# A change to a kernel

A Trainium2 kernel in raw Bass. Each change is traced through the code before it is run; then its result is given, and at the end why.

## The inputs

The reference program's inputs, by name, type and shape:

~~~text
x: float32 [3125, 256]
src: int32 [50000]
dst: int32 [50000]
edge_weight: float32 [50000]
edge_weight_n2: float32 [50000]
L0_gnn_W1: float32 [4, 64, 256]
L0_gnn_a1: float32 [4, 128]
L0_gnn_W2: float32 [256, 256]
L0_gnn_a2: float32 [512]
L1_gnn_gamma: float32 [256]
L1_gnn_beta: float32 [256]
L1_gnn_W_in: float32 [256, 256]
L1_gnn_b_in: float32 [256]
L1_gnn_W_out: float32 [256, 256]
L1_gnn_b_out: float32 [256]
L1_gnn_W_x2i: float32 [512, 512]
L1_gnn_b_x2i: float32 [512]
L1_gnn_W_h2h: float32 [256, 512]
~~~

## The kernel

This version passes the check below. Parts that the changes do not touch are left out, as marked.

~~~python
import concourse.bass as bass
from concourse import mybir
from contextlib import ExitStack, contextmanager
F32, I32, BF16, U32 = mybir.dt.float32, mybir.dt.int32, mybir.dt.bfloat16, mybir.dt.uint32
ALU, ACT, AX = mybir.AluOpType, mybir.ActivationFunctionType, mybir.AxisListType
N, D, E = 3125, 256, 50000
HEADS, HID = 4, 64
TN = 125
NT = N // TN
CH = 128
SH = 14
EC = 392
EP = EC * CH
IQ, IP = 4, 104
NI = IQ * IP
G = 8
NG = NI // G
RB = 16
RING = 8
# ... lines 20 to 25 left out
class Chain:
    def __init__(self, eng, sem):
        self.eng, self.sem, self.done, self.here, self.turn, self.per = eng, sem, 0, 0, None, 0
    def step(self, ins):
        ins.then_inc(self.sem, 1)
        self.here += 1
    def wait(self, back=0):
        n = self.done + self.here - back
        self.eng.wait_ge(self.sem, n if self.turn is None else self.turn * self.per + n)
# ... lines 35 to 44 left out
        self.turn, self.done, self.here = None, self.done + turns * per, 0
class Flow:
    def __init__(self, hbuf, res, s_tr, s_h, s_zc, s_w):
        self.hbuf, self.res, self.s_tr, self.s_h, self.s_zc, self.s_w = hbuf, res, s_tr, s_h, s_zc, s_w
@contextmanager
def turns_of(eng, turns, chain=None, per=0):
# ... lines 51 to 53 left out
    else:
        with chain.loop(turns, per) as i:
            yield i
def alternate(eng, count, step, chain=None, per=0):
    with turns_of(eng, count // 2, chain, 2 * per) as i:
        step(i * 2, 0, i)
        step(i * 2 + 1, 1, i)
    if count % 2:
        step(count - 1, 0, count // 2)
def skewed(eng, count, ahead, behind, chain=None, per=0):
    ahead(0, 0, 0)
    pairs = (count - 1) // 2 - 1
    with turns_of(eng, pairs, chain, 2 * per) as i:
        ahead(i * 2 + 1, 1, i)
        behind(i * 2, 0, i)
        ahead(i * 2 + 2, 0, i + 1)
        behind(i * 2 + 1, 1, i)
    for n in range(2 * pairs, count):
        if n + 1 < count:
            ahead(n + 1, (n + 1) % 2, (n + 1) // 2)
        behind(n, n % 2, n // 2)
def build(nc, x, src, dst, edge_weight, edge_weight_n2, W1, a1, W2, a2, gamma, beta,
          W_in, b_in, W_out, b_out, W_x2i, b_x2i, W_h2h, out):
    ctx = ExitStack()
    with ctx:
        held = []
        def sem(name):
            held.append(nc.alloc_semaphore(name=name))
            return held[-1]
        def end_stage():
            with nc.Block() as block:
                @block.gpsimd
                def _(pool):
                    nc.clear_and_free_semaphores(held)
            held.clear()
        def fence(block, name, engines=("sync", "scalar", "tensor", "vector")):
            s_here = sem(name)
            for which in engines:
                def program(eng):
                    eng.drain().then_inc(s_here, 1)
                    eng.wait_ge(s_here, len(engines))
                {"sync": block.sync, "scalar": block.scalar, "tensor": block.tensor,
                 "vector": block.vector, "gpsimd": block.gpsimd}[which](program)
        def sb(name, shape, dt=F32, scope=ctx):
            return scope.enter_context(nc.sbuf_tensor(name, shape, dt))
        def dram(name, shape, dt=F32):
            return nc.dram_tensor(name, shape, dt, kind="Internal").ap()
        rec_half = dram("rec_half", (EP, 4))
        rec_src = dram("rec_src", (EP, 4))
# ... lines 103 to 108 left out
        fin_tab, fout_tab = dram("fin_tab", (N, D)), dram("fout_tab", (N, D))
        bank = [ctx.enter_context(nc.psum_tensor(f"bank{i}", [128, 512], F32)) for i in range(8)]
# ... lines 111 to 113 left out
        ident = sb("ident", [128, 128])
        below = sb("below", [128, 128])
        ones = sb("ones", [128, 128])
        eps = sb("eps", [128, 1])
        KD = D // 128
        x_sb = sb("x_sb", [TN, NT, D])
        x_flat = x_sb[:].rearrange("p t d -> p (t d)")
        acc = sb("acc", [TN, NT * (D + HEADS)])
        w_aug = [sb(f"w_aug{i}", [128, KD, D + 2 * HEADS]) for i in range(2)]
        cnt_s = sb("cnt_s", [128, NT])
        cnt_d = sb("cnt_d", [128, NT])
        place_i = sb("place_i", [128, EC], I32)
        rec_s = sb("rec_s", [128, EC, 4])
# ... lines 127 to 131 left out
                    "weight": sb(name + "_weight", [128, NI]), "tiles": sb(name + "_tiles", [1, NI], I32)}
        it_s, it_d = item_arrays("src"), item_arrays("dst")
# ... lines 134 to 145 left out
        w_all = sb("w_all", [128, NI * HEADS])
        def scatter(name, pool, rec, to, first, last, ready=None):
# ... lines 148 to 185 left out
        def rank(name, tmp):
            digit, equal, run, place, tot, cnt, incl, off = tmp
            s_tot, s_sum, s_turn = sem(name + "_tot"), sem(name + "_sum"), sem(name + "_turn")
            def vector(dve, c, rec, low, buckets):
# ... lines 190 to 202 left out
                def count(b, i):
                    c.step(v.tensor_tensor_scan(run[:, i, :], equal[:, i, :], equal[:, i, :], off[:, bass.ds(b, 1)], ALU.add, ALU.bypass))
                def take(i):
                    c.step(v.copy_predicated(place[:], equal[:, i, :].bitcast(U32), run[:, i, :]))
# ... lines 207 to 234 left out
        with ExitStack() as scope:
# ... lines 236 to 251 left out
            s_iota, s_const, s_x, s_pad, s_in, s_c = (sem(k) for k in ("iota", "const", "in_x", "pad", "in_edges", "order_c"))
# ... lines 253 to 288 left out
                def _(pool):
                    for t, pattern, per in ((part, [[0, 1]], 1), (col, [[1, 128]], 0), (item_no, [[1, IQ]], IQ)):
                        nc.gpsimd.iota(t[:], pattern, base=0, channel_multiplier=per,
                                       allow_small_or_imprecise_dtypes=True).then_inc(s_iota, 1)
# ... lines 293 to 350 left out
                def _(act):
                    act.wait_ge(s_wt, 2)
                    for i, heads in enumerate((HEADS, 1)):
                        for k in range(KD):
                            nc.scalar.activation(w_aug[i][:, k, 0:D], bank[2 + 3 * i + k][:, 0:D], ACT.Copy)
                            nc.scalar.activation(w_aug[i][:, k, D:D + 2 * heads], bank[4 + 3 * i][:, k * 2 * heads:(k + 1) * 2 * heads], ACT.Copy)
# ... lines 357 to 376 left out
                def _(pe):
                    flag = pe.value_load(disorder[0:1, 0:1], min_val=0, max_val=1)
                    with pe.If(flag != 0):
                        for i in range(2):
                            passes[i][1](pe, TN if i == 0 else NT)
                @block.gpsimd
                def _(pool):
                    flag = pool.value_load(disorder[0:1, 0:1], min_val=0, max_val=1)
                    with pool.If(flag != 0):
                        for i in range(2):
                            pool.wait_ge(s_pl, i + 1)
                            scatter(f"sort{i}", pool, rec_u, rec_dst if i else rec_half, 0, EC // (2 * SH))
                            pool.sem_inc(s_sc, 1)
                @block.sync
                def _(sp):
                    flag = sp.value_load(disorder[0:1, 0:1], min_val=0, max_val=1)
                    with sp.If(flag != 0):
                        sp.wait_ge(s_sc, 1)
                        sp.dma_start(rec_u[:], rec_half.rearrange("(p j) f -> p j f", p=128)).then_inc(s_re, 16)
                        sp.wait_ge(s_re, 16)
            end_stage()
        def items(block, scope, name, which, recs, counts, it, attention):
            t25 = [sb(f"{name}_b{i}", [128, NT], F32, scope) for i in range(8)]
            start, end, sc, ec, n, ib, dl, tmp = t25
# ... lines 401 to 406 left out
            rows = sb(name + "_rows", [IP, IQ, CH * 4], F32, scope)
# ... lines 408 to 416 left out
            s_c, s_j, s_rows, s_t, s_tl, s_rw, s_tr, s_ed, s_b = (sem(name + k) for k in (
# ... lines 418 to 421 left out
            def _(dve):
# ... lines 423 to 461 left out
                if attention:
                    k2 = rows[:].rearrange("p q (s f) -> p (q s) f", f=4)[:, :, 0]
                    L = IQ * CH
# ... lines 465 to 485 left out
            def _(pool):
                pool.wait_ge(s_j, 1)
                for q in range(IQ):
                    nc.gpsimd.indirect_dma_start(rows[:, q, :], None, recs.rearrange("(c s) f -> c (s f)", s=CH),
                                                 bass.IndirectOffsetOnAxis(ap=jcol_i[:, q:q + 1], axis=0)).then_inc(s_rows, 16)
# ... lines 491 to 509 left out
            def _(pe):
                pe.wait_ge(s_rw, 1)
                for b, t in enumerate((loc, oth, wg, hi)):
                    for q in range(IQ):
                        nc.tensor.transpose(bank[b][:, q * IP:(q + 1) * IP], t[:, q, :], ident[0:IP, 0:IP])
                pe.drain().then_inc(s_tr, 1)
        def row_stats(block, name):
            s_c, s_v, s_q = sem(name + "_c"), sem(name + "_v"), sem(name + "_q")
# ... lines 518 to 535 left out
            def _(act):
                act.wait_ge(s_v, 1)
                nc.scalar.activation(rstd[:], rstd[:], ACT.Sqrt, bias=eps[0:TN, :]).then_inc(s_q, 1)
        def project(block, scope, name, srcs, weights, bias, width, func, finish, store, prepare=None, act_ahead=None):
            K = KD * srcs
            s_h, s_tr, s_ht, s_z, s_zc, s_c = (sem(name + k) for k in ("_h", "_tr", "_ht", "_z", "_zc", "_c"))
            s_w = [sem(name + f"_w{b}") for b in range(2)]
            hbuf = sb(name + "_hbuf", [TN, 2, K * 128], F32, scope)
            h_t = sb(name + "_h_t", [128, 2, K, TN], F32, scope)
            res = sb(name + "_res", [TN, 2, width], F32, scope)
            nb = (K + 3) // 4
            flow = Flow(hbuf=hbuf, res=res, s_tr=s_tr, s_h=s_h, s_zc=s_zc, s_w=s_w)
            def product(b):
                return bank[4 + b][0:TN, 0:width]
            @block.vector
            def _(dve):
                dve.sem_inc(s_h, 2)
                prepare(dve, Chain(dve, s_c), flow)
            @block.tensor
            def _(pe):
                pe.sem_inc(s_tr, 2)
                pe.sem_inc(s_z, 2)
                def ahead(n, b, r):
                    pe.wait_ge(s_h, n + 3)
                    pe.wait_ge(s_ht, n + 1)
                    for k in range(K):
                        last = nc.tensor.transpose(bank[2 * b + k // 4][:, (k % 4) * TN:(k % 4 + 1) * TN],
                                                   hbuf[:, b, k * 128:(k + 1) * 128], ident[0:TN, 0:TN])
                    last.then_inc(s_tr, 1)
                def behind(n, b, r):
                    pe.wait_ge(s_ht, n + 3)
                    pe.wait_ge(s_zc, n + 1)
                    for k in range(K):
# ... lines 569 to 575 stand in the diff
            def _(act):
                act.sem_inc(s_ht, 2)
                act.sem_inc(s_zc, 2)
                if act_ahead is not None:
                    act_ahead(act, 0, 0)
                def ahead(n, b, r):
                    if act_ahead is not None:
                        act_ahead(act, n + 1, 1 - b)
                    act.wait_ge(s_tr, n + 3)
                    act.wait_ge(s_z, n + 1)
                    for k in range(nb):
                        m = min(4, K - 4 * k)
                        last = nc.scalar.activation(h_t[:, b, 4 * k:4 * k + m, :],
                                                    bank[2 * b + k][:, 0:m * TN].rearrange("p (k n) -> p k n", k=m), func)
                    last.then_inc(s_ht, 1)
                def behind(n, b, r):
                    act.wait_ge(s_z, n + 3)
                    act.wait_ge(s_w[b], r * 16 + 16)
                    finish(act, n, product(b), res[:, b, :]).then_inc(s_zc, 1)
                skewed(act, NT, ahead, behind)
            @block.sync
            def _(sp):
                for b in range(2):
                    sp.sem_inc(s_w[b], 16)
                alternate(sp, NT, lambda n, b, r: store(sp, n, b, flow))
                for b in range(2):
                    sp.wait_ge(s_w[b], 16 + 16 * ((NT + 1 - b) // 2))
# ... lines 603 to 609 left out
        def table_store(table):
            def store(sp, n, b, flow):
                sp.wait_ge(flow.s_zc, n + 3)
                sp.dma_start(table[bass.ds(n * TN, TN), :], flow.res[:, b, 0:D]).then_inc(flow.s_w[b], 16)
            return store
        def split_tables(block, name, heads):
            s_c = sem(name)
# ... lines 617 to 626 left out
        def edge_softmax(block, scope, name, H):
            s_lo, s_l, s_sum, s_c = (sem(name + k) for k in ("_sel", "_look", "_sum", "_c"))
# ... lines 629 to 634 left out
            prod = sb(name + "_prod", [128, G, H, NT], F32, scope)
# ... lines 636 to 643 left out
            def _(sp):
                sp.sem_inc(s_lo, 2)
                def step(n, b, r):
                    sp.wait_ge(s_lo, n + 1)
                    sp.dma_start(rows_l[:, b, :], rows_of(row_local, n)).then_inc(s_r[b], 16)
                    sp.dma_start(rows_o[:, b, :], rows_of(row_other, n)).then_inc(s_r[b], 16)
                alternate(sp, NG, step)
# ... lines 651 to 679 left out
            def _(pe):
                pe.sem_inc(s_l, 2)
                def step(n, b, r):
# ... lines 683 to 692 left out
                    for k in range(G):
                        last = nc.tensor.matmul(bank[4 + b][:, k * 3 * H:(k + 1) * 3 * H], sel_l[0:TN, b, k * CH:(k + 1) * CH],
# ... lines 695 to 698 left out
            L = IQ * CH
# ... lines 700 to 702 left out
            res = sb(name + "_res", [IP, H, L], F32, scope)
# ... lines 704 to 737 left out
            def _(act):
                act.wait_ge(s_1, 1)
                for h in range(H):
                    nc.scalar.activation(e_t[:, h, :], bank[h][0:IP, :], ACT.Copy)
                act.drain().then_inc(s_2, 1)
            @block.vector
            def _(dve):
# ... lines 745 to 752 left out
                dve.drain().then_inc(s_3, 1)
# ... lines 754 to 760 left out
                dve.drain().then_inc(s_5, 1)
# ... lines 762 to 768 left out
                dve.drain().then_inc(s_7, 1)
                dve.wait_ge(s_8, 1)
                for h in range(H):
                    c(v.tensor_tensor(e_all[:, h, :].rearrange("e (p q) -> e q p", q=IQ),
                                      e_all[:, h, :].rearrange("e (p q) -> e q p", q=IQ),
                                      bank[h][:, 0:NI].rearrange("e (q p) -> e q p", q=IQ), ALU.subtract))
            fence(block, name + "_f2")
# ... lines 776 to 787 stand in the diff
                rows = sb(name + "_rowb", [128, RB, D + 1], F32, scope)
# ... lines 789 to 794 stand in the diff
                        def turn(i, begin=False):
                            for g in range(IXB):
                                pool.wait_ge(s_ix, i * IXB + (g + 1))
                                pool.sem_inc(s_turn, 1)
                                for k in range(g * G, (g + 1) * G):
                                    if k % 4 == 0 and not (begin and k < RB):
                                        used = i * UN + (k + 4 - RB)
                                        if heads == 1:
                                            pool.wait_ge(s_mm, used + RING)
                                        else:
                                            pool.wait_ge(s_use, used)
                                            pool.wait_ge(s_half, used)
                                        pool.sem_inc(s_turn, 1)
                                    nc.gpsimd.indirect_dma_start(rows[:, k % RB, 0:D], None, table,
                                                                 bass.IndirectOffsetOnAxis(ap=ix[:, k:k + 1], axis=0)).then_inc(s_g[k % RB], 16)
# ... lines 810 to 813 left out
                    def _(act):
                        def indices(i, g, begin=False):
                            if not begin:
                                act.wait_ge(s_mm, (i - 1) * UN + ((g + 1) * G + RING))
                            nc.scalar.activation(ix[:, g * G:(g + 1) * G], it["index"][:, bass.ds((i * IXB + g) * G, G)], ACT.Copy).then_inc(s_ix, 1)
                        def scale(n, k, r):
                            act.wait_ge(s_g[k], r * 16 + 16)
                            act.wait_ge(s_mm, n + 1)
                            for h in range(HH):
                                last = nc.scalar.activation(scaled[:, k % RING, h * HID:(h + 1) * HID], rows[:, k, h * HID:(h + 1) * HID],
                                                            ACT.Copy, scale=w_all[:, bass.ds(n * HEADS + h, 1)])
                            last.then_inc(s_half, 1)
# ... lines 826 to 834 stand in the diff
                            with act.Fori(0, NI // UN - 1) as i:
                                for g in range(IXB):
                                    for k in range(g * G, (g + 1) * G):
                                        scale(i * UN + k, k % RB, i * (UN // RB) + k // RB)
                                    if g >= 1:
                                        indices(i + 1, g - 1)
                                indices(i + 1, IXB - 1)
                            i = NI // UN - 1
                            for k in range(UN):
                                scale(i * UN + k, k % RB, i * (UN // RB) + k // RB)
                    @block.vector
                    def _(dve):
                        nc.vector.memset(into, 0.0)
                        nc.vector.memset(rows[:, :, D:D + 1], 1.0)
# ... lines 849 to 855 stand in the diff
                            if heads == 1:
                                nc.vector.tensor_scalar(o, col[:, 0:TN], it["local"][:, bass.ds(n, 1)],
                                                        weight[:, bass.ds(n, 1)], ALU.is_equal, ALU.mult).then_inc(s_sel, 1)
                            else:
                                nc.vector.tensor_scalar(o, col[:, 0:TN], it["local"][:, bass.ds(n, 1)],
                                                        None, ALU.is_equal).then_inc(s_sel, 1)
                                dve.wait_ge(s_g[k], r * 16 + 16)
                                wv = w_all[:, bass.ds(n * HEADS + HH, HEADS - HH)]
                                nc.vector.tensor_tensor(scaled[:, k % RING, HH * HID:].rearrange("e (h o) -> e h o", o=HID),
                                                        rows[:, k, HH * HID:D].rearrange("e (h o) -> e h o", o=HID),
                                                        wv.unsqueeze(2).to_broadcast([128, HEADS - HH, HID]), ALU.mult).then_inc(s_use, 1)
                        def tiles_of(n):
                            return nc.values_load_multi_w_load_instructions(
                                it["tiles"][0:1, bass.ds(n, RB)], engines=[mybir.EngineType.DVE], min_val=0, max_val=NT - 1,
# ... lines 870 to 878 stand in the diff
                        with dve.Fori(0, turns - 1) as i:
                            tiles = tiles_of(i * RB)
                            for k in range(RB):
                                make(i * RB + (k + LEAD), (k + LEAD) % RB, i + (k + LEAD) // RB)
                                add(i * RB + k, k, tiles[k])
                        at = (turns - 1) * RB
                        tiles = tiles_of(at)
                        for k in range(RB):
                            if k + LEAD < RB:
                                make(at + k + LEAD, k + LEAD, turns - 1)
# ... lines 889 to 911 stand in the diff
                nc.vector.tensor_scalar(flow.hbuf[:, b, :], x_flat[:, bass.ds(n * D, D)], mean[:, bass.ds(n, 1)], rstd[:, bass.ds(n, 1)],
                                        ALU.subtract, ALU.mult).then_inc(flow.s_h, 1)
            alternate(dve, NT, step)
        with ExitStack() as scope:
            with nc.Block() as block:
                with ExitStack() as inner:
                    items(block, inner, "id", 1, rec_dst, cnt_d, it_d, True)
                @block.gpsimd
                def _(pool):
                    scatter("sc1", pool, rec_s, rec_src, 0, part1)
# ... lines 922 to 933 left out
        W = D + HEADS
        aggregate("ag1", z_tab, it_d, W, acc[:], heads=HEADS)
        with ExitStack() as scope:
# ... lines 937 to 941 left out
            def prep_elu(dve, c, flow):
# ... lines 943 to 945 left out
                def ahead(n, b, r):
# ... lines 947 to 952 left out
                def behind(n, b, r):
                    dve.wait_ge(flow.s_tr, n + 1)
                    dve.wait_ge(s_ex, n + 1)
                    c.wait(0 if isinstance(n, int) and n == NT - 1 else 2)
                    v.tensor_tensor(flow.hbuf[:, b, :], up[:, b, :], ex[:, b, :], ALU.add).then_inc(flow.s_h, 1)
# ... lines 958 to 963 left out
            with nc.Block() as block:
                @block.gpsimd
                def _(pool):
                    scatter("sc2", pool, rec_s, rec_src, part1, part2)
                with ExitStack() as inner:
                    project(block, inner, "pr2", 1, w_aug[1], None, D + 2, ACT.Copy, attention_finish(1), table_store(z2_tab),
                            prepare=prep_elu, act_ahead=exp_step)
# ... lines 971 to 976 left out
        W_ = D + 1
        aggregate("ag2", z2_tab, it_d, W_, acc[:, 0:NT * W_], weight=w_all)
        hb = sb("hb", [TN, NT, D])
        hb_flat = hb[:].rearrange("p t d -> p (t d)")
        a_out = sb("a_out", [TN, NT * D])
        sq = a_out[:].rearrange("p (t d) -> p t d", d=D)
# ... lines 983 to 995 stand in the diff
                               (vec[:, 1, :], beta.rearrange("(o d) -> o d", o=1).to_broadcast([TN, D])),
                               (w_io[:, :, 0:D], W_in.rearrange("(k p) n -> p k n", p=128)),
# ... lines 998 to 1008 stand in the diff
                a3 = acc[:, 0:NT * W_].rearrange("p (t w) -> p t w", w=W_)
                c(nc.vector.tensor_scalar(spread[:], a3[:, :, D], 1e-30, None, ALU.max))
                c(nc.vector.reciprocal(spread[:], spread[:]))
                c(nc.vector.tensor_tensor(a3[:, :, 0:D], a3[:, :, 0:D], spread[:].unsqueeze(2).to_broadcast([TN, NT, D]), ALU.mult))
                c(nc.vector.tensor_tensor(x_sb[:], x_sb[:], a3[:, :, 0:D], ALU.add))
            row_stats(block, "st2")
            @block.vector
            def _(dve):
# ... lines 1017 to 1024 left out
                c(v.tensor_scalar(hb[:], hb[:], 0.0, None, ALU.max))
                dve.drain().then_inc(s_v, 1)
                dve.wait_ge(s_p, 1)
                c(v.tensor_scalar(vec[:, 2, :], bank[0][0:TN, 0:D], 1.0 / N, None, ALU.mult))
                c(v.tensor_tensor(hb[:], hb[:], tall(2), ALU.subtract))
                c(v.tensor_tensor(sq, hb[:], hb[:], ALU.mult))
                dve.drain().then_inc(s_v, 1)
# ... lines 1032 to 1040 stand in the diff
            @block.scalar
            def _(act):
                act.wait_ge(s_v, 3)
                nc.scalar.activation(vec[:, 3, :], vec[:, 3, :], ACT.Sqrt, bias=eps[0:TN, :]).then_inc(s_q, 1)
            @block.tensor
            def _(pe):
                for i, (t, s) in enumerate(((hb[:], s_p), (sq, s_p2))):
                    pe.wait_ge(s_v, i + 1)
                    for k in range(NT):
                        last = nc.tensor.matmul(bank[i][0:TN, 0:D], ones[0:TN, 0:TN], t[:, k, :], start=(k == 0), stop=(k == NT - 1))
                    last.then_inc(s, 1)
            fence(block, "f7")
            def prep_copy(dve, c, flow):
                def step(n, b, r):
                    dve.wait_ge(flow.s_tr, n + 1)
                    nc.vector.tensor_copy(flow.hbuf[:, b, :], hb_flat[:, bass.ds(n * D, D)]).then_inc(flow.s_h, 1)
                alternate(dve, NT, step)
            def io_finish(act, n, product, res):
                return nc.scalar.activation(res, product, ACT.Copy)
            s_w2 = sem("fout_w")
            def io_store(sp, n, b, flow):
                sp.wait_ge(flow.s_zc, n + 3)
                sp.dma_start(fout_tab[bass.ds(n * TN, TN), :], flow.res[:, b, D:2 * D]).then_inc(s_w2, 16)
                sp.wait_ge(s_w2, n * 16 + 16)
                sp.dma_start(fin_tab[bass.ds(n * TN, TN), :], flow.res[:, b, 0:D]).then_inc(flow.s_w[b], 16)
# ... lines 1066 to 1104 stand in the diff
        "L1_gnn_W_x2i", "L1_gnn_b_x2i", "L1_gnn_W_h2h"]
def kernel(**inputs):
    import numpy as np
    import concourse.bacc as bacc
    from concourse.bass_utils import run_bass_kernel_spmd
    nc = bacc.Bacc("TRN2", target_bir_lowering=False, num_devices=1)
    arrays, args = {}, []
# ... lines 1112 to 1119 left out
~~~

## The check

Each version is built for the chip and then run in the instruction-level simulator with its race detector on. The run must end, and the outputs must be finite and agree with the reference within bounds. A version can fail by a data race, a semaphore race, a deadlock, NaN or inf, wrong values, a read of memory that it has not written, or a refusal by the build. The simulator fills memory that was never written with NaN and refuses most reads of bytes that still belong to an earlier tile.

## Change 1, to the kernel above

~~~diff
--- before.py
+++ after.py
@@ -569,7 +569,7 @@
                         last = nc.tensor.matmul(product(b), h_t[:, b, k, :], weights[:, k, 0:width],
                                                 start=(k == 0), stop=(k == K - 1 and bias is None))
                     if bias is not None:
-                        last = nc.tensor.matmul(product(b), ones[0:1, 0:TN], bias[:], start=False, stop=True)
+                        last = nc.tensor.matmul(product(b), ones16[:], bias, start=False, stop=True)
                     last.then_inc(s_z, 1)
                 skewed(pe, NT, ahead, behind)
             @block.scalar
@@ -776,12 +776,13 @@
             @block.scalar
             def _(act):
                 nc.scalar.activation(w_all[:, 0:NI * H].rearrange("e (n h) -> e h n", h=H), e_all[:], ACT.Exp)
-        def aggregate(name, table, it, W, into, weight=None, heads=1):
+        def aggregate(name, table, it, W, into, weight=None, heads=1, beside=None):
             s_g = [sem(name + f"_g{k}") for k in range(RB)]
             s_ix, s_half, s_use, s_sel, s_mm, s_add, s_z, s_turn = (
                 sem(name + k) for k in ("_ix", "_half", "_use", "_sel", "_mm", "_add", "_z", "_turn"))
             IXB = 4
             UN = IXB * G
+            BANKS = RING if beside is None else RING // 2
             HH = heads // 2
             with ExitStack() as scope:
                 ix = sb(name + "_ixb", [128, UN], I32, scope)
@@ -789,6 +790,7 @@
                 sel = sb(name + "_selb", [128, RING, TN], F32, scope)
                 scaled = sb(name + "_scl", [128, RING, D], F32, scope) if heads > 1 else None
                 with nc.Block() as block:
+                    other = None if beside is None else beside(block, scope)
                     @block.gpsimd
                     def _(pool):
                         pool.wait_ge(s_z, 1)
@@ -826,9 +828,33 @@
                         if heads == 1:
                             for g in range(IXB):
                                 indices(0, g, True)
-                            with act.Fori(1, NI // UN) as i:
-                                for g in range(IXB):
-                                    indices(i, g)
+                            if beside is None:
+                                with act.Fori(1, NI // UN) as i:
+                                    for g in range(IXB):
+                                        indices(i, g)
+                            else:
+                                other.free(act)
+                                def with_tiles(i, begin=False):
+                                    m = (i - 1) * 2
+                                    indices(i, 0)
+                                    if not begin:
+                                        other.take(act, m - 1, 1, i - 2)
+                                    other.bring(act, m)
+                                    indices(i, 1)
+                                    other.turned(act, m)
+                                    indices(i, 2)
+                                    other.take(act, m, 0, i - 1)
+                                    other.bring(act, m + 1)
+                                    indices(i, 3)
+                                    other.turned(act, m + 1)
+                                with_tiles(1, True)
+                                with act.Fori(2, NI // UN) as i:
+                                    with_tiles(i)
+                                m = 2 * (NI // UN - 1)
+                                other.bring(act, m)
+                                other.take(act, m - 1, 1, m // 2 - 1)
+                                other.turned(act, m)
+                                other.take(act, m, 0, m // 2)
                         else:
                             for g in range(IXB):
                                 indices(0, g, True)
@@ -849,7 +875,7 @@
                         dve.drain().then_inc(s_z, 1)
                         dve.wait_ge(s_z, 1)
                         dve.sem_inc(s_mm, RING)
-                        dve.sem_inc(s_add, RING)
+                        dve.sem_inc(s_add, BANKS)
                         def make(n, k, r):
                             dve.wait_ge(s_mm, n + 1)
                             o = sel[:, k % RING, :]
@@ -870,9 +896,9 @@
                                 skip_runtime_bounds_check_because="the items' tiles are sums of at most NT marks, less one")[1]
                         def add(n, k, t):
                             dve.wait_ge(s_mm, n + (1 + RING))
-                            dve.wait_ge(s_add, n + RING)
+                            dve.wait_ge(s_add, n + BANKS)
                             o = into[:, bass.ds(t * W, W)]
-                            nc.vector.tensor_tensor(o, o, bank[k % RING][0:TN, 0:W], ALU.add).then_inc(s_add, 1)
+                            nc.vector.tensor_tensor(o, o, bank[k % BANKS][0:TN, 0:W], ALU.add).then_inc(s_add, 1)
                         for k in range(LEAD):
                             make(k, k, 0)
                         turns = NI // RB
@@ -889,23 +915,39 @@
                             add(at + k, k, tiles[k])
                     @block.tensor
                     def _(pe):
-                        with pe.Fori(0, NI // RB) as i:
+                        def product(i, k):
+                            n = i * RB + k
+                            o = bank[k % BANKS][0:TN, :]
+                            pe.wait_ge(s_sel, n + 1)
+                            pe.wait_ge(s_add, n + 1)
+                            if heads == 1:
+                                pe.wait_ge(s_g[k], i * 16 + 16)
+                                nc.tensor.matmul(o[:, 0:W], sel[:, k % RING, :], rows[:, k, 0:W], start=True, stop=True).then_inc(s_mm, 1)
+                            else:
+                                nc.tensor.matmul(o[:, D:W], sel[:, k % RING, :], w_all[:, bass.ds(n * HEADS, HEADS)], start=True, stop=True)
+                                pe.wait_ge(s_use, n + 1)
+                                pe.wait_ge(s_half, n + 1)
+                                nc.tensor.matmul(o[:, 0:D], sel[:, k % RING, :], scaled[:, k % RING, :], start=True, stop=True).then_inc(s_mm, 1)
+                        def turn(i, begin=False, end=False):
                             for k in range(RB):
-                                n = i * RB + k
-                                o = bank[k % RING][0:TN, :]
-                                pe.wait_ge(s_sel, n + 1)
-                                pe.wait_ge(s_add, n + 1)
-                                if heads == 1:
-                                    pe.wait_ge(s_g[k], i * 16 + 16)
-                                    nc.tensor.matmul(o[:, 0:W], sel[:, k % RING, :], rows[:, k, 0:W], start=True, stop=True).then_inc(s_mm, 1)
-                                else:
-                                    nc.tensor.matmul(o[:, D:W], sel[:, k % RING, :], w_all[:, bass.ds(n * HEADS, HEADS)], start=True, stop=True)
-                                    pe.wait_ge(s_use, n + 1)
-                                    pe.wait_ge(s_half, n + 1)
-                                    nc.tensor.matmul(o[:, 0:D], sel[:, k % RING, :], scaled[:, k % RING, :], start=True, stop=True).then_inc(s_mm, 1)
+                                product(i, k)
+                                if other is not None and 2 <= k < 2 + other.steps and not begin:
+                                    other.multiply(pe, i - 1, k - 2)
+                                if other is not None and k == RB - 6 and not end:
+                                    other.transpose(pe, i)
+                        turns = NI // RB
+                        if other is None:
+                            with pe.Fori(0, turns) as i:
+                                turn(i)
+                        else:
+                            other.begin(pe)
+                            turn(0, begin=True)
+                            with pe.Fori(1, turns - 1) as i:
+                                turn(i)
+                            turn(turns - 1, end=True)
                 end_stage()
         ROUNDS = EC // (2 * SH)
-        part1, part2 = 8, 11
+        part1, part2 = 11, ROUNDS
         def prep_norm(dve, c, flow):
             def step(n, b, r):
                 dve.wait_ge(flow.s_tr, n + 1)
@@ -983,13 +1025,15 @@
         vec = sb("vec", [TN, 4, D])
         w_io = sb("w_io", [128, KD, 2 * D])
         w_g = sb("w_g", [128, 3 * KD, 2 * D])
-        b_io = sb("b_io", [1, 2 * D])
-        b_g = sb("b_g", [1, 2 * D])
+        b_all = sb("b_all", [1, 4 * D])
+        b_parts = sb("b_parts", [1, 3, 4 * D], BF16)
+        b_rows = sb("b_rows", [3, 4 * D], BF16)
+        ones16 = sb("ones16", [3, TN], BF16)
+        b_io, b_g = b_rows[:, 0:2 * D], b_rows[:, 2 * D:4 * D]
         s_rc, s_c, s_p, s_p2, s_v, s_q, s_w = (sem("bn" + k) for k in ("_rc", "_c", "_p", "_p2", "_v", "_q", "_w"))
         with nc.Block() as block:
-            @block.gpsimd
-            def _(pool):
-                scatter("sc3", pool, rec_s, rec_src, part2, ROUNDS)
+            with ExitStack() as inner:
+                items(block, inner, "is", 0, rec_src, cnt_s, it_s, False)
             @block.sync
             def _(sp):
                 for to, of in ((vec[:, 0, :], gamma.rearrange("(o d) -> o d", o=1).to_broadcast([TN, D])),
@@ -998,11 +1042,15 @@
                                (w_io[:, :, D:2 * D], W_out.rearrange("(k p) n -> p k n", p=128)),
                                (w_g[:, 0:2 * KD, :], W_x2i.rearrange("(k p) n -> p k n", p=128)),
                                (w_g[:, 2 * KD:3 * KD, :], W_h2h.rearrange("(k p) n -> p k n", p=128)),
-                               (b_io[:, 0:D], b_in.rearrange("(o d) -> o d", o=1)),
-                               (b_io[:, D:2 * D], b_out.rearrange("(o d) -> o d", o=1)),
-                               (b_g[:], b_x2i.rearrange("(o d) -> o d", o=1))):
+                               (b_all[:, 0:D], b_in.rearrange("(o d) -> o d", o=1)),
+                               (b_all[:, D:2 * D], b_out.rearrange("(o d) -> o d", o=1)),
+                               (b_all[:, 2 * D:4 * D], b_x2i.rearrange("(o d) -> o d", o=1))):
                     sp.dma_start(to, of).then_inc(s_w, 16)
                 sp.wait_ge(s_w, 16 * 9)
+                sp.wait_ge(s_v, 4)
+                for k in range(3):
+                    sp.dma_start(b_rows[k:k + 1, :], b_parts[:, k, :]).then_inc(s_w, 16)
+                sp.wait_ge(s_w, 16 * 12)
             @block.vector
             def _(dve):
                 c = Chain(dve, s_rc)
@@ -1032,9 +1080,15 @@
                 dve.wait_ge(s_p2, 1)
                 c(v.tensor_scalar(vec[:, 3, :], bank[1][0:TN, 0:D], 1.0 / N, None, ALU.mult))
                 dve.drain().then_inc(s_v, 1)
+                dve.wait_ge(s_w, 16 * 9)
+                v.memset(ones16[:], 1.0)
+                for k in range(3):
+                    c(v.tensor_copy(b_parts[:, k, :], b_all[:]))
+                    if k < 2:
+                        c(v.tensor_tensor(b_all[:], b_all[:], b_parts[:, k, :], ALU.subtract))
+                dve.drain().then_inc(s_v, 1)
                 dve.wait_ge(s_q, 1)
                 c(v.reciprocal(vec[:, 3, :], vec[:, 3, :]))
-                dve.wait_ge(s_w, 16 * 9)
                 c(v.tensor_tensor(vec[:, 3, :], vec[:, 3, :], vec[:, 0, :], ALU.mult))
                 c(v.tensor_tensor(hb[:], hb[:], tall(3), ALU.mult))
                 c(v.tensor_tensor(hb[:], hb[:], tall(1), ALU.add))
@@ -1066,39 +1120,148 @@
             with ExitStack() as inner:
                 project(block, inner, "fp", 1, w_io, b_io, 2 * D, ACT.Copy, io_finish, io_store, prepare=prep_copy)
         end_stage()
+        aggregate("ag3", fin_tab, it_d, D, acc[:, 0:NT * D], weight=it_d["weight"])
+        gate_tab = dram("gate_tab", (N, 2 * D))
+        class Beside:
+            K = 2 * KD
+            steps = 2 * KD + 1
+            def __init__(self, block, scope):
+                self.rows = sb("gate_rows", [TN, self.K * 128], F32, scope)
+                self.cols = sb("gate_cols", [128, self.K, TN], F32, scope)
+                self.res = sb("gate_res", [TN, 2, 2 * D], F32, scope)
+                self.s_in, self.s_tr, self.s_ht, self.s_z, self.s_res = (
+                    sem("gate" + k) for k in ("_in", "_tr", "_cols", "_prod", "_res"))
+                self.s_w = [sem(f"gate_w{b}") for b in range(2)]
+                @block.sync
+                def _(sp):
+                    for b in range(2):
+                        sp.sem_inc(self.s_w[b], 16)
+                    def step(m, b, r):
+                        sp.wait_ge(self.s_res, m + 2)
+                        sp.dma_start(gate_tab[bass.ds(m * TN, TN), :], self.res[:, b, :]).then_inc(self.s_w[b], 16)
+                    alternate(sp, NT, step)
+                    for b in range(2):
+                        sp.wait_ge(self.s_w[b], 16 + 16 * ((NT + 1 - b) // 2))
+            def free(self, act):
+                act.sem_inc(self.s_ht, 1)
+                act.sem_inc(self.s_res, 1)
+            def bring(self, act, m):
+                act.wait_ge(self.s_tr, m + 1)
+                for i, of in enumerate((acc[:, 0:NT * D], hb_flat)):
+                    last = nc.scalar.activation(self.rows[:, i * D:(i + 1) * D], of[:, bass.ds(m * D, D)], ACT.Copy)
+                last.then_inc(self.s_in, 1)
+            def turned(self, act, m):
+                act.wait_ge(self.s_tr, m + 2)
+                act.wait_ge(self.s_z, m + 1)
+                nc.scalar.activation(self.cols[:], bank[6][:, 0:self.K * TN].rearrange("p (k n) -> p k n", k=self.K), ACT.Copy).then_inc(self.s_ht, 1)
+            def take(self, act, m, b, r):
+                act.wait_ge(self.s_z, m + 2)
+                act.wait_ge(self.s_w[b], r * 16 + 16)
+                nc.scalar.activation(self.res[:, b, :], bank[7][0:TN, :], ACT.Copy).then_inc(self.s_res, 1)
+            def begin(self, pe):
+                pe.sem_inc(self.s_tr, 1)
+                pe.sem_inc(self.s_z, 1)
+            def transpose(self, pe, m):
+                pe.wait_ge(self.s_in, m + 1)
+                pe.wait_ge(self.s_ht, m + 1)
+                for k in range(self.K):
+                    last = nc.tensor.transpose(bank[6][:, k * TN:(k + 1) * TN], self.rows[:, k * 128:(k + 1) * 128], ident[0:TN, 0:TN])
+                last.then_inc(self.s_tr, 1)
+            def multiply(self, pe, m, step):
+                if step == 0:
+                    pe.wait_ge(self.s_ht, m + 2)
+                    pe.wait_ge(self.s_res, m + 1)
+                    nc.tensor.matmul(bank[7][0:TN, :], ones16[:], b_g, start=True, stop=False)
+                    return
+                k = step - 1
+                w_row = k if k < KD else k + KD
+                last = nc.tensor.matmul(bank[7][0:TN, :], self.cols[:, k, :], w_g[:, w_row, :], start=False, stop=(k == self.K - 1))
+                if k == self.K - 1:
+                    last.then_inc(self.s_z, 1)
+        aggregate("ag4", fout_tab, it_s, D, a_out[:], weight=it_s["weight"], beside=Beside)
         with ExitStack() as scope:
+            rows = sb("gru_rows", [TN, 2, D], F32, scope)
+            cols = sb("gru_cols", [128, 2, KD, TN], F32, scope)
+            base = sb("gru_base", [TN, 2, 2 * D], F32, scope)
+            total = sb("gru_total", [TN, 2, 2 * D], F32, scope)
+            gate = sb("gru_gate", [TN, 2, 2 * D], F32, scope)
+            outb = sb("gru_outb", [TN, 2, D], F32, scope)
+            s_in, s_tr, s_ht, s_z, s_sum, s_gate, s_fin, s_out, s_c = (sem("gru" + k) for k in (
+                "_in", "_tr", "_cols", "_prod", "_sum", "_gate", "_fin", "_out", "_c"))
+            s_ld, s_st = ([sem(f"gru_{k}{b}") for b in range(2)] for k in ("load", "store"))
             with nc.Block() as block:
-                items(block, scope, "is", 0, rec_src, cnt_s, it_s, False)
-            end_stage()
-        aggregate("ag3", fin_tab, it_d, D, acc[:, 0:NT * D], weight=it_d["weight"])
-        aggregate("ag4", fout_tab, it_s, D, a_out[:], weight=it_s["weight"])
-        with ExitStack() as scope:
-            outb = sb("outb", [TN, 2, D], F32, scope)
-            s_go = sem("gru_out")
-            def prep_gru(dve, c, flow):
-                v = nc.vector
-                def ahead(n, b, r):
-                    dve.wait_ge(flow.s_tr, n + 1)
-                    for i, s in enumerate((acc[:, 0:NT * D], a_out[:], hb_flat)):
-                        last = v.tensor_copy(flow.hbuf[:, b, i * D:(i + 1) * D], s[:, bass.ds(n * D, D)])
-                    last.then_inc(flow.s_h, 1)
-                def behind(n, b, r):
-                    dve.wait_ge(flow.s_zc, n + 3)
-                    dve.wait_ge(flow.s_w[b], r * 16 + 16)
-                    o, gate, new = outb[:, b, :], flow.res[:, b, 0:D], flow.res[:, b, D:2 * D]
-                    c(v.tensor_tensor(o, hb_flat[:, bass.ds(n * D, D)], new, ALU.subtract))
-                    c(v.tensor_tensor(o, o, gate, ALU.mult))
-                    c(v.tensor_tensor(o, o, new, ALU.add))
-                    v.tensor_tensor(o, o, x_flat[:, bass.ds(n * D, D)], ALU.add).then_inc(s_go, 1)
-                skewed(dve, NT, ahead, behind, c, 3)
-            def gates(act, n, product, res):
-                nc.scalar.activation(res[:, 0:D], product[:, 0:D], ACT.Sigmoid)
-                return nc.scalar.activation(res[:, D:2 * D], product[:, D:2 * D], ACT.Tanh)
-            def out_store(sp, n, b, flow):
-                sp.wait_ge(s_go, n + 1)
-                sp.dma_start(out[bass.ds(n * TN, TN), :], outb[:, b, :]).then_inc(flow.s_w[b], 16)
-            with nc.Block() as block:
-                project(block, scope, "gr", 3, w_g, b_g, 2 * D, ACT.Copy, gates, out_store, prepare=prep_gru)
+                @block.sync
+                def _(sp):
+                    for b in range(2):
+                        sp.sem_inc(s_st[b], 16)
+                    def load(n, b, r):
+                        sp.wait_ge(s_sum, n + 1)
+                        sp.dma_start(base[:, b, :], gate_tab[bass.ds(n * TN, TN), :]).then_inc(s_ld[b], 16)
+                    def store(n, b, r):
+                        sp.wait_ge(s_out, n + 1)
+                        sp.dma_start(out[bass.ds(n * TN, TN), :], outb[:, b, :]).then_inc(s_st[b], 16)
+                    skewed(sp, NT, load, store)
+                    for b in range(2):
+                        sp.wait_ge(s_st[b], 16 + 16 * ((NT + 1 - b) // 2))
+                @block.gpsimd
+                def _(pool):
+                    def bring(n, b, r):
+                        pool.wait_ge(s_tr, n + 1)
+                        nc.gpsimd.tensor_copy(rows[:, b, :], a_out[:, bass.ds(n * D, D)]).then_inc(s_in, 1)
+                    def residual(n, b, r):
+                        pool.wait_ge(s_fin, n + 3)
+                        nc.gpsimd.tensor_tensor(outb[:, b, :], outb[:, b, :], x_flat[:, bass.ds(n * D, D)], ALU.add).then_inc(s_out, 1)
+                    skewed(pool, NT, bring, residual)
+                @block.tensor
+                def _(pe):
+                    pe.sem_inc(s_tr, 2)
+                    pe.sem_inc(s_z, 2)
+                    def turn(n, b, r):
+                        pe.wait_ge(s_in, n + 1)
+                        pe.wait_ge(s_ht, n + 1)
+                        for k in range(KD):
+                            last = nc.tensor.transpose(bank[b][:, k * TN:(k + 1) * TN], rows[:, b, k * 128:(k + 1) * 128], ident[0:TN, 0:TN])
+                        last.then_inc(s_tr, 1)
+                    def product(n, b, r):
+                        pe.wait_ge(s_ht, n + 3)
+                        pe.wait_ge(s_sum, n + 1)
+                        for k in range(KD):
+                            last = nc.tensor.matmul(bank[2 + b][0:TN, :], cols[:, b, k, :], w_g[:, KD + k, :], start=(k == 0), stop=(k == KD - 1))
+                        last.then_inc(s_z, 1)
+                    skewed(pe, NT, turn, product)
+                @block.scalar
+                def _(act):
+                    act.sem_inc(s_ht, 2)
+                    act.sem_inc(s_gate, 2)
+                    def turned(n, b, r):
+                        act.wait_ge(s_tr, n + 3)
+                        act.wait_ge(s_z, n + 1)
+                        nc.scalar.activation(cols[:, b], bank[b][:, 0:KD * TN].rearrange("p (k n) -> p k n", k=KD), ACT.Copy).then_inc(s_ht, 1)
+                    def gates(n, b, r):
+                        act.wait_ge(s_sum, n + 3)
+                        act.wait_ge(s_fin, n + 1)
+                        nc.scalar.activation(gate[:, b, 0:D], total[:, b, 0:D], ACT.Sigmoid)
+                        nc.scalar.activation(gate[:, b, D:2 * D], total[:, b, D:2 * D], ACT.Tanh).then_inc(s_gate, 1)
+                    skewed(act, NT, turned, gates)
+                @block.vector
+                def _(dve):
+                    dve.sem_inc(s_sum, 2)
+                    dve.sem_inc(s_fin, 2)
+                    c = Chain(dve, s_c)
+                    v = nc.vector
+                    def totals(n, b, r):
+                        dve.wait_ge(s_z, n + 3)
+                        dve.wait_ge(s_ld[b], r * 16 + 16)
+                        dve.wait_ge(s_gate, n + 1)
+                        v.tensor_tensor(total[:, b, :], base[:, b, :], bank[2 + b][0:TN, :], ALU.add).then_inc(s_sum, 1)
+                    def state(n, b, r):
+                        dve.wait_ge(s_gate, n + 3)
+                        dve.wait_ge(s_st[b], r * 16 + 16)
+                        o, keep, new = outb[:, b, :], gate[:, b, 0:D], gate[:, b, D:2 * D]
+                        c(v.tensor_tensor(o, hb_flat[:, bass.ds(n * D, D)], new, ALU.subtract))
+                        c(v.tensor_tensor(o, o, keep, ALU.mult))
+                        v.tensor_tensor(o, o, new, ALU.add).then_inc(s_fin, 1)
+                    skewed(dve, NT, totals, state, c, 2)
             end_stage()
 _INS = ["x", "src", "dst", "edge_weight", "edge_weight_n2", "L0_gnn_W1", "L0_gnn_a1", "L0_gnn_W2", "L0_gnn_a2",
         "L1_gnn_gamma", "L1_gnn_beta", "L1_gnn_W_in", "L1_gnn_b_in", "L1_gnn_W_out", "L1_gnn_b_out",
~~~

### Trace

**1. Hunks in order.**
- project: the bias matmul takes `ones16` [3,125] and `bias` [3,512], both BF16.
- aggregate: gains `beside`; `BANKS` becomes 4 when it is set. Added around it are ACT `with_tiles`, PE `product`/`turn` peeling, and DVE adds on `bank[k % BANKS]`.
- part1, part2: 8, 11 become 11, 14; scatter "sc3" goes.
- bn block: `items("is")` moves in; `b_all`, `b_parts`, `b_rows`, `ones16`; fourth `s_v`; `s_w` up to 192.
- `Beside`: banks 6 and 7, `gate_tab`, seven semaphores.
- The last stage is rewritten over five engines with `skewed`, banks 0-3.

**2. Bias rows.** Does anything read `b_rows` early? DVE waits `s_w` 144, splits `b_all` three times into BF16, drains to `s_v` 4. SP waits 4, sends three [1,1024] rows and waits 192. SP then enters fence "f7", and PE passes "f7" before the fp products. `ones16` is set before the same drain. The gamma wait only moved earlier, and the first nine loads need nothing from DVE after items, so no cycle arises. Both matmul operands are BF16 and PSUM output is fp32. Three BF16 parts carry the fp32 bias closely.

**3. Scatter and items.** ROUNDS = 392 // 28 = 14, so 0-11 and 11-14 cover all rounds, and `rec_src` is finished in the pr2 block, ahead of the bn block. Could bn's matmul into bank 0 meet items' readers of banks 0-3? The evacuating lines are left out. If DVE evacuates, its program precedes the `s_v` 1 drain. If ACT does, its queue reaches the row_stats Sqrt later, and the Trainium skill gives ScalarE strict FIFO; the remaining DVE use of that result is in left-out lines. No fault is shown by the printed lines.

**4. Four banks in ag4.** `s_add` starts at 4. Product n=4 waits 5, which is add 0, so bank 0 is free. Add n waits n+4, its predecessors. DVE makes n+LEAD before add n, needing matmul n+LEAD-8, while PE can reach n+3; that works for any LEAD up to 11. LEAD's value is left out, but makes run over an eight-slot ring.

**5. Beside.** Turns are 26 and tiles 25.
- Turn 0 transposes tile 0 at k=10. Turn 1 multiplies tile 0 at k=2..6 and transposes tile 1. Turn 24 multiplies 23 and transposes 24; turn 25 multiplies 24.
- For m=0: `bring` waits `s_tr` 1 (from `begin`); transpose waits `s_in` 1 and `s_ht` 1; `turned` waits `s_tr` 2 and `s_z` 1; multiply waits `s_ht` 2 and `s_res` 1; `take` waits `s_z` 2.
- ACT for i=1: `indices(1,1)` waits for 16 matmuls, past transpose 0, whose `bring` was already issued. `indices(1,2)` waits for 24, past multiply 0, whose `turned(0)` was already issued. `indices(2,0)` waits for 40, past multiply 1, with `turned(1)` and `take(0)` issued.
- Last: bring 24, take 23 (r=11), turned 24, take 24 (r=12).
- Transposes fill 500 of 512 columns of bank 6. `w_row` gives 0, 1, 4, 5, and the last stage uses 2, 3, matching the old order acc, a_out, hb. Bank 7's group stands alone in its bank, so another bank's `start` does not clear its bits, as the Trainium skill states the zero region is one bank. This stage is consistent.

**6. Space.** The ag4 scope gains about 8 KiB for Beside and the bias arrays another 8 KiB. Some persistent allocations are left out, so a total cannot be formed.

**7. Last stage, slot reuse.** `total[b]` is guarded by `s_gate` n+1, `gate[b]` by `s_fin` n+1, `outb[b]` by `s_st`, `base[b]` by `s_sum` n+1, banks 0-1 by `s_ht` n+1, banks 2-3 by `s_sum` n+1, and `rows[b]` by `s_tr` n+1. With presets of 2 each names use n-2. Buffers are safe. GpSimd touches only SBUF.

**8. Last stage, order between engines.** Can every engine's order be met together? `skewed` issues ahead(0), ahead(1), behind(0), ahead(2), behind(1).
- PE: turn(0), turn(1), product(0), turn(2), product(1).
- Pool: bring(0), bring(1), residual(0), bring(2), residual(1).
- ACT: turned(0), turned(1), gates(0), turned(2).
- DVE: totals(0), totals(1), state(0).

By hand:
- bring(0) and bring(1) pass on `s_tr` preset 2, so `s_in` = 2. Pool then stops in residual(0) at `pool.wait_ge(s_fin, n + 3)`, needing 3 while the preset is 2.
- PE runs turn(0) and turn(1). ACT's turned(0) makes `s_ht` 3 and product(0) makes `s_z` 3. PE then enters turn(2) at `pe.wait_ge(s_in, n + 1)`, needing 3; `s_in` is 2.
- DVE runs totals(0) once `s_z` is 3 and base 0 is loaded; `s_sum` becomes 3. It enters totals(1) at `dve.wait_ge(s_z, n + 3)`, needing 4; `s_z` is 3.
- ACT does turned(1) and gates(0), so `s_gate` is 3, then waits in turned(2) for `s_tr` 5; it is 4.
- SP has loaded bases 0 and 1 and waits in store(0) for `s_out` 1.

**9. Does another increment break it?** `s_in` 3 comes only from bring(2), behind residual(0) on Pool. `s_fin` 3 comes only from state(0), behind totals(1) on DVE. `s_z` 4 comes only from product(1), behind turn(2) on PE, which needs `s_in` 3. The presets are already spent, and a wait holds its engine's later instructions. The circle is totals(1) → product(1) → turn(2) → bring(2) → residual(0) → state(0) → totals(1). It does not depend on timing.

The removed code had no such circle: DVE performed both the hbuf fill and the final add, its ahead(2) coming after behind(0), and its `behind(0)` needed product 0, not product 1. Here totals(1), which needs product 1, was placed in front of state(0).

**10. Weighing.** Earlier stages show no fault on printed lines; the remaining uncertainty there is left-out code and space. The circle in the final stage is certain on every schedule at the first tiles, before any output row is stored. The forecast is a hang.

Verdict before the run: it deadlocks (chance of passing: 4 in 100).

### Result

The version deadlocked.

~~~text
DeadlockException: Deadlock detected!
simulate(): machine quiescent with 5 timeline(s) still parked — deadlock:
  Core 0: PL waits for DVE, DVE waits for PE, PE waits for PL.
  The program has branches, so an instruction said to be still to come may never run.
  Core 0: PL is stuck at I-10669 (FusedRegOps, just before kernel.py:1213): gru_fin (Sem106) is 2 and must be >= 3. DVE I-10076 (TensorTensor, kernel.py:1263) would add 1, but comes 10 instructions after I-10674, where DVE is stuck; 4 more instructions would add to it.
  Core 0: DVE is stuck at I-10674 (FusedRegOps, just before kernel.py:1256): gru_prod (Sem103) is 3 and must be >= 4. PE I-9938 (Matmult, kernel.py:1229) adds 1 on each pass of its loop, and PE is stuck in that loop at I-9940; 4 more instructions would add to it.
  Core 0: PE is stuck at I-9940 (EventSemaphore, just before kernel.py:1223): gru_in (Sem100) is 2 and must be >= 3. PL I-9865 (TensorCopy, kernel.py:1210) adds 1 on each pass of its loop, and PL is stuck in that loop at I-10669; 3 more instructions would add to it.
  Core 0: SP is stuck at I-10664 (FusedRegOps, just before kernel.py:1202): gru_out (Sem107) is 0 and must be >= 1. PL I-9877 (TensorTensor, kernel.py:1213) would add 1, but comes 1 instruction after I-10669, where PL is stuck; 4 more instructions would add to it.
  Core 0: ACT is stuck at I-10003 (EventSemaphore, just before kernel.py:1239): gru_tr (Sem101) is 4 and must be >= 5. PE I-9930 (Matmult, kernel.py:1223) adds 1 on each pass of its loop, and PE is stuck in that loop at I-9940; 3 more instructions would add to it.
~~~

## Trying a fix

Steps 8 and 9 found this circle: PL lacks `gru_fin` 3, DVE at `totals(1)` lacks `gru_prod` 4, PE at `turn(2)` lacks `gru_in` 3; SP and ACT only wait behind it. A repair must let `state(0)` precede `totals(1)`; ordering DVE alone does that, leaving buffers and counts unchanged.

~~~diff
--- before.py
+++ after.py
@@ -1262,5 +1262,8 @@
                         c(v.tensor_tensor(o, o, keep, ALU.mult))
                         v.tensor_tensor(o, o, new, ALU.add).then_inc(s_fin, 1)
-                    skewed(dve, NT, totals, state, c, 2)
+                    def tile(n, b, r):
+                        totals(n, b, r)
+                        state(n, b, r)
+                    alternate(dve, NT, tile, c, 2)
             end_stage()
 _INS = ["x", "src", "dst", "edge_weight", "edge_weight_n2", "L0_gnn_W1", "L0_gnn_a1", "L0_gnn_W2", "L0_gnn_a2",
~~~

`state(0)` needs only `gates(0)`, which follows `totals(0)` and `turned(1)`. It frees `residual(0)`, `bring(2)`, `turn(2)` and `product(1)`, hence `totals(1)`; later tiles repeat this. Tile 24 still gets buffer 0 and turn 12, and the chain still advances two per tile, four per loop turn. The risks are the left-out `Chain.loop` body, so far shown only with `skewed`, and wrong values or a race at the end, which the deadlock hid. Chance of passing: 88 in 100.

The patched version passed the check.

The pass confirms that the reordered DVE program opens the circle in the simulator and gives correct results; no chip was run. The patch cures the fault. It gives up the overlap of `totals(n + 1)` with `gates(n)`. "must let `state(0)` precede `totals(1)`" is too strong: issuing `bring(2)` before `residual(0)` also opens the circle. "needs only `gates(0)`" omits `dve.wait_ge(s_st[b], r * 16 + 16)`, which the preset meets.

## Why change 1 failed

The deciding rule comes from the code: a wait holds everything behind it in that engine's program. Before the change one DVE program held both ends of the pipeline: the fill of tile 2 also stood behind the final add of tile 0, but no step that waits for product 1 stood in front of that add. A chip would hang as well: the presets and waits admit no other order, and the Trainium skill's page on debugging hangs lists an unsatisfiable set of semaphore waits as a cause.

The trace in hindsight. Step 8 decided it, and step 9 closed the circle.

One slip, in step 7: "With presets of 2 each" is false for `s_st`, which SP presets to 16 per buffer. Its wait `r * 16 + 16` still means the use two tiles earlier, so the conclusion stands.

Steps 3, 4 and 6 leaned on left-out lines: the readers of banks 0-3, `LEAD`, and the space total. Reaching the last block shows that the build accepted the space and that the earlier stages ran to their end in the simulator. The patched version keeps those stages and clears the remaining doubts within the check.

To carry over. When a change moves two steps of a software pipeline onto one engine, write out each engine's issue order for the first three tiles and follow every wait to its increment. An engine feeding the start and finishing the end needs a lead at least equal to the sum of the leads of those other engines on which the circle runs from the `behind` step back to the `ahead` step. Here that sum was two, one on DVE and one on PE, against a lead of one on Pool; either raise the lead or take one out of the sum.
